# A change to a kernel

A Trainium2 kernel in raw Bass. Each change is traced through the code before it is run; then its result is given, and at the end why.

## The inputs

From the reference program:

~~~python
kernel_name = 'mk_adaln_d1_jaxref_r4_543b01'
~~~

The reference program's inputs, by name, type and shape:

~~~text
L0_attn_x: float32 [8, 512, 256]
L0_attn_norm_w: float32 [256]
L0_attn_W_in: float32 [256, 1024]
L0_attn_conv_w: float32 [512, 1, 4]
L0_attn_conv_b: float32 [512]
L0_attn_W_x: float32 [512, 96]
L0_attn_W_dt: float32 [64, 512]
L0_attn_b_dt: float32 [512]
L0_attn_A_log: float32 [512, 16]
L0_attn_D_skip: float32 [512]
L0_attn_W_out: float32 [512, 256]
L0_ffn_Wg: float32 [256, 8]
L0_ffn_gamma: float32 [8, 256]
L0_ffn_beta: float32 [8, 256]
L0_ffn_W1: float32 [8, 256, 1024]
L0_ffn_b1: float32 [8, 1024]
L0_ffn_W2: float32 [8, 1024, 256]
L0_ffn_b2: float32 [8, 256]
L0_c: float32 [8, 256]
L0_wmod: float32 [256, 1536]
~~~

## The kernel

This version passes the check below. Parts that the changes do not touch are left out, as marked.

~~~python
import concourse.bass as bass
from concourse import mybir
from contextlib import ExitStack
F32 = mybir.dt.float32
U32 = mybir.dt.uint32
I32 = mybir.dt.int32
ALU = mybir.AluOpType
ACT = mybir.ActivationFunctionType
AX = mybir.AxisListType
NB, L, D = 8, 512, 256
DIN, NS, R, K = 512, 16, 64, 4
E, F = 8, 1024
P = 128
NTOK = NB * L
CH = DIN // P
TI = L // P
# ... lines 17 to 21 left out
LATE = 8
LOOSE = (1, 3, 5)
BEGIN = 12
TILES = 2 * NTOK // P + E - 1
TABLES = ((0, 9), (9, 32), (41, TILES - 41))
# ... lines 27 to 35 left out
def adaln_kernel(nc, x, norm_w, W_in, conv_w, conv_b, W_x, W_dt, b_dt, A_log, D_skip, W_out,
# ... lines 37 to 39 left out
    mod_d = dram("mod_d", (NB, 6 * D))
# ... lines 41 to 44 left out
    with ctx:
# ... lines 46 to 54 left out
        Q = psum[:, 4:6, :]
        MOD_PS = psum[:, 1:4, :]
        YT = psum[:, 4:8, :]
        program(nc, ctx, sem, ident, tab, psum, T, dA, Q, MOD_PS, YT, mod_d, b_d, h_d, rows_d, out,
                x, norm_w, W_in, conv_w, conv_b, W_x, W_dt, b_dt, A_log, D_skip, W_out, Wg, cT, wmod,
                gamma, beta, W1, b1, W2, b2)
def program(nc, ctx, sem, ident, tab, PS, T, dA, Q, MOD_PS, YT, mod_d, b_d, h_d, rows_d, out,
            x, norm_w, W_in, conv_w, conv_b, W_x, W_dt, b_dt, A_log, D_skip, W_out, Wg, cT, wmod,
            gamma, beta, W1, b1, W2, b2):
    with ExitStack() as own:
# ... lines 65 to 89 left out
        w2_sb = sb("w2_sb", [P, E, FC, D])
# ... lines 91 to 95 left out
        sz = [home(3), sb("sz1", [P, CH, L])]
# ... lines 97 to 136 left out
        zeros = sb("zeros", [P, P])
        ones = sb("ones", [P, P])
# ... lines 139 to 171 left out
        m8 = w2_sb[0:NB, 3, :, :].rearrange("p k d -> p (k d)")[:, 0:6 * D]
# ... lines 173 to 175 left out
        xs_of = [xin[:, :, :], two_of(xc)[0], *two_of(u), *two_of(dt), *two_of(sz)]
        s_w = sem("weights_loaded")
# ... lines 178 to 184 left out
        s_id = sem("ident_steps")
# ... lines 186 to 192 left out
        s_m8 = sem("mod_rows_copied")
        s_modr = sem("mod_rows_ready")
        s_modst = sem("mod_stored")
# ... lines 196 to 199 left out
        s_x1st = sem("x_of_second_loaded")
# ... lines 201 to 216 left out
        s_zp = sem("z_ps")
        s_z = sem("z_ready")
# ... lines 219 to 300 left out
        Z0_PS = (PS[:, 6, :], PS[:, 7, :], Q[:, 1, :], Q[:, 0, :])
        BANK = (1, 0, 1, 0)
        XB, OB = 0, 1
# ... lines 304 to 365 left out
        def _(sp):
# ... lines 367 to 370 left out
            sp.dma_start(xs_of[1], x[L:2 * L, :].rearrange("(i p) d -> p i d", p=P)).then_inc(s_x1st, 16)
            for dst, src in ((nw[:, :], norm_w), (cw[:, :, :], conv_w), (cb[:, :], conv_b), (bdt[:, :], b_dt),
                             (dsk[:, :], D_skip), (aneg[:, :, :], A_log),
                             (wg[:, :, :], Wg.rearrange("(k p) n -> p k n", p=P))):
                sp.dma_start(dst, src).then_inc(s_w, 16)
            sp.wait_ge(s_modr, 1)
            sp.dma_start(mod_d[:, 0:2 * D], m8[:, 0:2 * D]).then_inc(s_modst, 16)
            sp.wait_ge(s_modst, 16)
# ... lines 379 to 389 left out
            def store_h(n):
                sp.wait_ge(s_h, n + 1)
                sp.dma_start(rows(h_d, n), hmod[:, :, :]).then_inc(s_hst, 16)
# ... lines 393 to 402 left out
            def load_gate(n):
                after(sp, s_sc, 16 * 2 * TI * n)
                for i in range(TI):
                    sp.dma_start(xrow[:, i, D + 2:XW], mod_d[n:n + 1, 5 * D:6 * D].to_broadcast([P, D])).then_inc(s_gl, 16)
            def load_brep(n, s):
# ... lines 408 to 410 left out
                sp.dma_start(brep[:, s % 4, :], b_d[bass.ds(n, 1), s, :].to_broadcast([P, L])).then_inc(s_br[s % 4], 16)
# ... lines 412 to 433 left out
            def tile_pieces(t, which):
                e = expert_of(t)
                for k in which:
# ... lines 437 to 439 left out
                    if slot_of(g) >= 3:
                        sp.wait_ge(s_zp, NB * CH)
# ... lines 442 to 449 left out
            def late_rows(t):
                i = t - BEGIN
                sp.wait_ge(s_tab, 2 if t < TABLES[2][0] else 3)
                sp.wait_ge(s_sc, 16 * (2 * TI * 6 if t < TABLES[2][0] else 2 * TI * NB + E + 1))
                if i >= XR:
                    sp.wait_ge(s_yin, t - XR + 1)
                elif i % XR == 0:
                    sp.wait_ge(s_yin, BEGIN - 1)
                elif i % XR == 3:
                    sp.wait_ge(s_yin, BEGIN)
                else:
                    sp.wait_ge(s_scan, NB * UNITS - NB * UNITS % RING + (2, 2, 3, 3, 4)[i])
                row = sp.value_load(tab[0:1, 1, t:t + 1], min_val=0, max_val=E * EROWS)
                sp.dma_start(xgl(t), rows_d[bass.ds(row, P), :]).then_inc(s_cx[i % XR], 16)
# ... lines 464 to 480 left out
            def prologue():
                sp.dma_start(**mod_rows(1, 0, 2, modp[:, :, :])).then_inc(s_modp, 16)
# ... lines 483 to 496 stand in the diff
                        load_mod(n - 1)
                    if has_r and s == 0:
# ... lines 499 to 532 left out
                    if has_r and s == 10:
                        store_h(n + 2)
# ... lines 535 to 545 left out
            def epilogue():
# ... lines 547 to 553 left out
                late_rows(BEGIN)
                sp.wait_ge(s_dBu, NB * UNITS)
                all_w2(5)
                for t in (BEGIN + 1, BEGIN + 2, BEGIN + 4):
                    late_rows(t)
                sp.wait_ge(s_dA, NB * UNITS)
                all_w2(4)
                late_w1(BEGIN + 1)
                sp.wait_ge(s_tr, NB * UNITS - TI)
# ... lines 563 to 571 stand in the diff
                    if t > BEGIN and t - 1 + XR < TILES:
                        late_rows(t - 1 + XR)
                sp.wait_ge(s_st, 16 * TILES)
# ... lines 575 to 577 left out
        def _(pool):
            pool.memset(mhalf[:, :], -0.5)
            pool.memset(mone[:, :], -1.0)
            pool.memset(ones[:, :], 1.0)
            pool.memset(used[:, :], 0.0)
            pool.memset(zeros[:, :], 0.0)
            for k in range(2):
                pool.memset(last_of[:, k:k + 1], float(TABLES[k][1] - 1))
            pool.memset(lower[:, :], 0.0).then_inc(s_id, 1)
# ... lines 587 to 593 left out
            pool.wait_ge(s_id, 1)
# ... lines 595 to 599 left out
            pool.memset(ident[:, :], 0.0).then_inc(s_id, 1)
            pool.wait_ge(s_id, 2)
            pool.affine_select(out=ident[:, :], in_=ident[:, :], compare_op=ALU.not_equal, fill=1.0, base=0,
                               pattern=[[-1, P]], channel_multiplier=1).then_inc(s_id, 1)
            pl1, pl, pr, ol = sem("pool_links_ln1"), sem("pool_links_mod"), sem("pool_links_rms"), sem("pool_links_o")
            def rstd_on(s, count, which, src, add, ready):
                nc.gpsimd.tensor_tensor(tmp[:, which, :], src, add, ALU.add).then_inc(s, 1)
                pool.wait_ge(s, count)
                return nc.gpsimd.tensor_tensor(rs[:, which, :], tmp[:, which, :], mhalf[:, 0:TI], ALU.pow).then_inc(ready, 1)
            def shift_on(s, count, which, ready):
                nc.gpsimd.tensor_tensor(nb[:, which, :], mv[:, which, :, 0], mone[:, 0:TI], ALU.mult).then_inc(s, 1)
                pool.wait_ge(s, count)
                nc.gpsimd.tensor_tensor(nb[:, which, :], nb[:, which, :], rs[:, which, :], ALU.mult).then_inc(ready, 1)
            def ln1(first, count, group):
                at = slice(first * TI, (first + count) * TI)
                many = slice(0, count * TI)
                pool.wait_ge(s_ln1, first + count)
                nc.gpsimd.tensor_tensor(tmp1[:, at], mv1[:, at, 1], eps[:, 0, many], ALU.add).then_inc(pl1, 1)
                nc.gpsimd.tensor_tensor(nb1[:, at], mv1[:, at, 0], mone[:, many], ALU.mult).then_inc(pl1, 1)
                pool.wait_ge(pl1, 3 * group + 2)
                nc.gpsimd.tensor_tensor(rs1[:, at], tmp1[:, at], mhalf[:, many], ALU.pow).then_inc(pl1, 1)
                pool.wait_ge(pl1, 3 * group + 3)
                nc.gpsimd.tensor_tensor(nb1[:, at], nb1[:, at], rs1[:, at], ALU.mult).then_inc(s_ln1r, 1)
            def p_mod(n):
# ... lines 624 to 626 left out
                nc.gpsimd.tensor_tensor(h, h, modp[:, 1, :].unsqueeze(1).to_broadcast([P, TI, D]), ALU.mult).then_inc(pl, 1)
                pool.wait_ge(pl, n)
                nc.gpsimd.tensor_tensor(h, h, modp[:, 0, :].unsqueeze(1).to_broadcast([P, TI, D]), ALU.add).then_inc(s_h, 1)
            def rms(n):
                pool.wait_ge(s_sq, n + 1)
                rstd_on(pr, n + 1, 3, ssq[:, :], eps[:, 0, 0:TI], s_rms)
            def gate(n, p, chunks=range(CH)):
                pool.wait_ge(s_zs, n + 1)
                for c in chunks:
                    pool.wait_ge(s_g, n * CH + c + 1)
                    nc.gpsimd.tensor_tensor(gT[:, c, :], gT[:, c, :], sz[p][:, c, :], ALU.mult).then_inc(s_gate, 1)
# ... lines 638 to 641 left out
            def o_scale(n):
                pool.wait_ge(s_x1n, n + 1)
                nc.gpsimd.tensor_tensor(xf[:, :, :], xf[:, :, :], modo[:, 2, :].unsqueeze(1).to_broadcast([P, TI, D]), ALU.mult).then_inc(ol, 1)
            def o_shift(n):
                pool.wait_ge(ol, 8 * n + 4)
                nc.gpsimd.tensor_tensor(xf[:, :, :], xf[:, :, :], modo[:, 1, :].unsqueeze(1).to_broadcast([P, TI, D]), ALU.add).then_inc(s_xfm, 1)
# ... lines 648 to 653 left out
            def base_gate(n):
# ... lines 655 to 657 left out
                nc.gpsimd.tensor_tensor(gated_rows(n), xf[:, :, :], modo[:, 3, :].unsqueeze(1).to_broadcast([P, TI, D]), ALU.mult).then_inc(ol, 1)
            def base_sum(n):
                pool.wait_ge(ol, 8 * n + 8)
                nc.gpsimd.tensor_tensor(x1[:, :, :], x1[:, :, :], gated_rows(n), ALU.add).then_inc(s_base, 1)
            def token_mask(n):
                pool.wait_ge(s_oh, n + 1)
                after(pool, s_cntp, n)
                nc.gpsimd.tensor_tensor(mask[:, :, :], ohs[:, 0, :, :], ohs[:, 1, :, :], ALU.add).then_inc(s_mask, 1)
            def positions(n):
# ... lines 667 to 673 left out
                nc.gpsimd.tensor_tensor(prod[:, :, 0:4], prod[:, :, 0:4], prod[:, :, 4:8], ALU.add).then_inc(s_pos, 1)
                pool.wait_ge(s_pos, 5 * n + 2)
                nc.gpsimd.tensor_tensor(prod[:, :, 0:2], prod[:, :, 0:2], prod[:, :, 2:4], ALU.add).then_inc(s_pos, 1)
                pool.wait_ge(s_pos, 5 * n + 3)
                nc.gpsimd.tensor_tensor(prod[:, :, 0], prod[:, :, 0], prod[:, :, 1], ALU.add).then_inc(s_pos, 1)
# ... lines 679 to 696 left out
            def pad_row():
# ... lines 698 to 701 left out
                nc.gpsimd.tensor_tensor(dq[:, :], cnt_sb[:, TI, :], pcol[:, :].to_broadcast([P, E]), ALU.add).then_inc(s_pad, 1)
# ... lines 703 to 718 left out
            def choose(k):
                first, count = TABLES[k]
# ... lines 721 to 726 left out
                if k < 2:
                    nc.gpsimd.tensor_tensor(taken[:, :], rk[:, :], last_of[:, k:k + 1].to_broadcast([P, E]), ALU.subtract).then_inc(s_took, 1)
                nc.gpsimd.tensor_tensor(sel(k), rk[:, :].unsqueeze(2).to_broadcast([P, E, count]),
                                        jrow[:, 0:count].unsqueeze(1).to_broadcast([P, E, count]), ALU.subtract).then_inc(s_sel, 1)
            def chosen(k):
                first, count = TABLES[k]
                pool.wait_ge(s_sel, 4 * k + 3)
                nc.gpsimd.tensor_tensor(sel(k), sel(k), av[:, :].unsqueeze(2).to_broadcast([P, E, count]), ALU.mult).then_inc(s_sel, 1)
                if k < 2:
# ... lines 736 to 738 left out
                    nc.gpsimd.tensor_tensor(used[:, :], used[:, :], taken[:, :], ALU.add).then_inc(s_took, 1)
            def tile_out(t):
# ... lines 741 to 744 left out
                pool.indirect_dma_start(out, bass.IndirectOffsetOnAxis(ap=idx[:, t % 2:t % 2 + 1], axis=0),
                                        ysb[:, :], None, bounds_check=NTOK - 1, oob_is_err=False, compute_op=ALU.add).then_inc(s_st, 16)
            def late_out(t):
# ... lines 748 to 751 left out
                pool.indirect_dma_start(out, bass.IndirectOffsetOnAxis(ap=token[:, i % XR:i % XR + 1], axis=0),
                                        ysl[:, i % YR, :], None, bounds_check=NTOK - 1, oob_is_err=False, compute_op=ALU.add).then_inc(s_st, 16)
# ... lines 754 to 763 left out
                    nc.gpsimd.tensor_tensor(dBu[:, i % RING, :], u[p][:, c, :], brep[:, s % 4, :], ALU.mult).then_inc(s_dBu, 1)
            def prologue():
                pool.wait_ge(s_csilu, 1)
# ... lines 767 to 776 stand in the diff
                    if has_o and s == 3:
                        inputs(n, p, s, has_o, (0, 1))
# ... lines 779 to 799 left out
                        gate(n - 1, 1 - p, (0, 1))
                    if 4 <= n <= 7 and s == (3 if n == 7 else 6):
# ... lines 802 to 807 stand in the diff
                        p_mod(n + 2)
                    if n == 7 and s == 9:
# ... lines 810 to 869 left out
        def _(act):
# ... lines 871 to 873 left out
            for dst, src in ((win[:, :, :], W_in.rearrange("(k p) n -> p k n", p=P)),
                             (wx[:, :, :], W_x.rearrange("(k p) n -> p k n", p=P)),
                             (wdt[:, :], W_dt), (wout[:, :, :], W_out.rearrange("(k p) n -> p k n", p=P))):
                act.dma_start(dst, src).then_inc(s_w, 16)
            def load_gate(n):
                act.wait_ge(s_sc, 16 * 2 * TI * n)
                for i in range(TI):
                    act.dma_start(xrow[:, i, D + 2:XW], mod_d[n:n + 1, 5 * D:6 * D].to_broadcast([P, D])).then_inc(s_gl, 16)
# ... lines 882 to 884 left out
            def mod_copy(j):
                act.wait_ge(s_modps, j + 1)
                nc.scalar.activation(m8[:, j * 512:(j + 1) * 512], MOD_PS[0:NB, j, :], ACT.Copy).then_inc(s_m8, 1)
            def decay_rates():
                nc.scalar.activation(aneg[:, :, :], aneg[:, :, :], ACT.Exp).then_inc(s_aexp, 1)
                act.wait_ge(s_aexp, 1)
                nc.scalar.activation(aneg[:, :, :], aneg[:, :, :], ACT.Copy, scale=-1.0).then_inc(s_aexp, 1)
# ... lines 892 to 897 left out
            def p_norm(n, src, group, at):
                act.wait_ge(s_ln1r, group + 1)
                after(act, s_hst, 16 * n)
                after(act, s_xn, n)
                for i in range(TI):
                    last = nc.scalar.activation(hmod[:, i, :], src[:, i, :], ACT.Identity, bias=nb1[:, at(i)], scale=rs1[:, at(i)])
                last.then_inc(s_hn, 1)
# ... lines 905 to 923 left out
            def norm_t(n, c):
                act.wait_ge(s_xntp, n + 1)
                nc.scalar.activation(xnT[:, c, :], Q[:, c, :], ACT.Copy, scale=nw[:, c:c + 1]).then_inc(s_xnt if c else s_xnt0, 1)
# ... lines 927 to 930 left out
            def z_in(n, p, c, first_use):
                act.wait_ge(s_zp, n * CH + c + 1)
                if first_use:
                    act.wait_ge(s_ln1, NB)
                nc.scalar.activation(sz[p][:, c, :], Q[:, BANK[c], :], ACT.Copy).then_inc(s_z, 1)
# ... lines 936 to 938 left out
            def silu_z(n, p):
                act.wait_ge(s_z, n * CH + CH)
                nc.scalar.activation(sz[p][:, :, :], sz[p][:, :, :], ACT.Silu).then_inc(s_zs, 1)
            def exps_again():
                nc.scalar.preload_act_table_set("natural_log_exp_and_others")
            def xd_copy(n):
                act.wait_ge(s_xdp, n + 1)
                after(act, s_bst, 16 * n)
                nc.scalar.activation(xd[:, :], Q[0:XD, XB, :], ACT.Copy).then_inc(s_xd, 1)
                act.wait_ge(s_xd, n + 1)
                act.dma_start(b_d[n:n + 1, :, :].rearrange("a s l -> (a s) l"), xd[R:R + NS, :]).then_inc(s_bst, 16)
            def c_copy(n, p):
                act.wait_ge(s_cp, n + 1)
                nc.scalar.activation(ct[:, p, :, :], Q[:, XB, 0:TI * XD].rearrange("p (i n) -> p i n", i=TI)[:, :, R + NS:XD],
                                     ACT.Copy).then_inc(s_c, 1)
# ... lines 954 to 966 left out
            def times_c(n, p, s, k):
# ... lines 968 to 971 left out
                nc.scalar.activation(hc[:, k, :], T[:, 1, :], ACT.Copy, scale=ct[:, p, DT + k, s:s + 1]).then_inc(s_hc, 1)
# ... lines 973 to 1006 left out
            def count_in(n):
# ... lines 1008 to 1010 left out
                nc.scalar.activation(cnt_sb[:, :, :], Q[:, XB, 0:(TI + 1) * E].rearrange("p (i e) -> p i e", e=E), ACT.Copy).then_inc(s_cnt, 1)
# ... lines 1012 to 1016 left out
            def rank_in(k, bank):
                act.wait_ge(s_rkp, k + 1)
                nc.scalar.activation(rk[:, :], Q[:, bank, 0:E], ACT.Copy).then_inc(s_rk, 1)
# ... lines 1020 to 1030 left out
            def table_in(k, bank):
                first, count = TABLES[k]
                act.wait_ge(s_tabp, k + 1)
                nc.scalar.activation(tab[0:1, :, first:first + count],
                                     Q[0:1, bank, 0:128].rearrange("p (a j) -> p a j", a=2)[:, :, 0:count], ACT.Copy).then_inc(s_tab, 1)
# ... lines 1036 to 1046 left out
            def tile_id(t):
                r = t % 2
                act.wait_ge(s_txp, t + 1)
                after(act, s_st, 16 * (t - 1))
                nc.scalar.activation(idx[:, r:r + 1], xg(t)[:, D + 1:D + 2], ACT.Copy).then_inc(s_idx, 1)
# ... lines 1052 to 1067 left out
            def tile_hin(t, half):
                r = t % 2
                act.wait_ge(s_thp, 2 * t + half + 1)
                if t >= LATE:
                    after(act, s_typ, t - 1)
                if t == LATE + 1:
                    act.wait_ge(s_hst, 16 * NB)
                bank = banks(t)[1 + half]
                for f in range(FC // 2):
# ... lines 1077 to 1082 stand in the diff
                for i in range(TI):
# ... lines 1084 to 1104 stand in the diff
                                         scale=cw[:, c, PAD:K]).then_inc(s_xi, 1)
# ... lines 1106 to 1114 stand in the diff
                conv_first(2)
# ... lines 1116 to 1126 stand in the diff
                        act.wait_ge(s_dtp, c + 1)
# ... lines 1128 to 1150 stand in the diff
                        o_xhat(n - 1, (2 * s - 26, 2 * s - 25))
# ... lines 1152 to 1164 stand in the diff
                        softplus_exp(n + 1, 1 - p, 3)
                    if has_p and s == 15:
                        z_in(n + 1, 1 - p, 3, not has_o)
                    if has_p and s == 10:
                        c_copy(n + 1, 1 - p)
                    if s == 7:
                        silu_z(n, p)
                        if has_p:
# ... lines 1173 to 1178 stand in the diff
                        norm(n + 1, (2, 3))
                    if n in (3, 7) and s == 1:
                        one_hots(n // 4)
# ... lines 1182 to 1198 left out
                    if n == 7 and s == 12:
                        tile_hin(LATE + 2, 1)
# ... lines 1201 to 1210 left out
                    if n == 7 and s == 15:
                        tile_hin(LATE + 3, 1)
                    decays(n, p, s, (3,), has_o)
                    if has_p and s == 9:
                        xd_copy(n + 1)
                    times_c_before(n, p, s, 1, has_o)
                    if has_p and s == 2:
                        norm_t(n + 1, 0)
                    if has_p and s in (3, 4, 5, 6):
                        conv_in(n + 1, 1 - p, s - 3, XB)
                    if n == 7 and s in (4, 5):
                        tile_hin(LATE, s - 4)
                    if has_o and s == 10:
                        scores_in(n - 1)
                    if 4 <= n <= 6 and s == 0:
                        tile_hin(t - 1, 1)
                    if has_p and s == 11:
                        softplus_in(n + 1, 1 - p, 1, not has_o)
                    if n == 7 and s == 11:
                        tile_hin(LATE + 2, 0)
# ... lines 1231 to 1236 left out
                    if n == 7 and s == 14:
                        tile_hin(LATE + 3, 0)
                    if has_r and s == 14:
                        squares(n + 2, range(TI))
                    if n == 6 and s == 15:
                        tile_hin(t + 1, 0)
                        tile_hin(t + 1, 1)
            def epilogue():
# ... lines 1245 to 1256 left out
                rank_in(2, OB)
                one_hots(2)
                table_in(2, XB)
# ... lines 1260 to 1265 stand in the diff
                last = nc.tensor.matmul(PS[:, 0, :], c0[:, k, :], wmod_sb[:, k, 0:2 * D], start=(k == 0), stop=(k == DC - 1))
            last.then_inc(s_m0, 1)
            pe.wait_ge(s_csilu, 1)
# ... lines 1269 to 1275 left out
            pe.wait_ge(s_id, 3)
# ... lines 1277 to 1292 left out
            def in_proj_z(n, c):
                if c < 2:
                    pe.wait_ge(s_dtr, (n - 1) * CH + c + 3)
                else:
                    pe.wait_ge(s_z, n * CH + c - 1)
# ... lines 1298 to 1300 left out
                last.then_inc(s_zp, 1)
# ... lines 1302 to 1349 left out
            def out_proj(n, projected, i):
                if i == 0:
                    after(pe, s_xnt, projected)
                    pe.wait_ge(s_hload, 16 * (n + 1))
                if i == 2:
                    pe.wait_ge(s_opr, 2 * n + 1)
                at = slice((i % 2) * D, (i % 2 + 1) * D)
                nc.tensor.matmul(Q[:, OB, at], ident[:, :], hres[:, i, :], start=True, stop=False)
                for c in range(CH):
                    if i == 0:
                        pe.wait_ge(s_gate, n * CH + c + 1)
                    last = nc.tensor.matmul(Q[:, OB, at], gT[:, c, i * P:(i + 1) * P], wout[:, c, :], start=False, stop=(c == CH - 1))
                last.then_inc(s_op, 1)
# ... lines 1363 to 1368 left out
            def scores(n):
                pe.wait_ge(s_xft, n + 1)
                for i in range(TI):
                    for c in range(DC):
# ... lines 1373 to 1385 stand in the diff
                for c in range(CH):
                    for k in range(DC):
# ... lines 1388 to 1392 left out
                def z_first(c):
                    for k in range(DC):
                        last = nc.tensor.matmul(Z0_PS[c], win[:, k, DIN + c * P:DIN + (c + 1) * P], xnT[:, k, :],
                                                start=(k == 0), stop=(k == DC - 1))
                    last.then_inc(s_zp, 1)
                for c in range(3):
                    z_first(c)
                for c in range(CH):
                    pe.wait_ge(s_xc0, c + 1)
                    last = nc.tensor.matmul(Q[0:XD, XB, :], wx[:, c, :], xc[0][:, c, :],
# ... lines 1403 to 1410 left out
                z_first(3)
            def counts(n):
                pe.wait_ge(s_mask, n + 1)
                at = Q[:, XB, 0:(TI + 1) * E].rearrange("p (i e) -> p i e", e=E)
                nc.tensor.matmul(at, ones[0:1, :], cnt_sb[0:1, TI, :].unsqueeze(1).to_broadcast([1, TI + 1, E]),
# ... lines 1416 to 1421 left out
            def rank(k, bank):
                pe.wait_ge(s_av, k + 1)
                at = Q[:, bank, 0:E]
                nc.tensor.matmul(at, lower[:, :], av[:, :], start=True, stop=False, skip_group_check=True)
                for e in range(E - 1):
                    last = nc.tensor.matmul(at[:, e + 1:], ones[:, :], av[:, e:e + 1].to_broadcast([P, E - 1 - e]),
                                            start=False, stop=(e == E - 2), skip_group_check=True)
                last.then_inc(s_rkp, 1)
            def table(k, bank):
                first, count = TABLES[k]
# ... lines 1432 to 1517 left out
            def body(n, p, has_o, has_p, has_r):
                t = 2 * (n - 3)
                def last_y():
                    pe.wait_ge(s_z, (n + 1) * CH)
# ... lines 1522 to 1526 left out
                for s in range(NS):
# ... lines 1528 to 1534 left out
                    if has_p and s == 1:
                        if has_o:
                            pe.wait_ge(s_g, n * CH)
                        else:
                            pe.wait_ge(s_z, CH)
# ... lines 1540 to 1594 left out
                    if 3 <= n <= 6 and s == 14:
                        pe.wait_ge(s_z, (n + 1) * CH + 3)
# ... lines 1597 to 1599 left out
                        tile_h(LATE + 3, 1)
                    if 3 <= n <= 5 and s == 15:
# ... lines 1602 to 1610 stand in the diff
                    states(n, s, 1)
                    states(n, s, 3)
# ... lines 1613 to 1633 left out
                    if has_o and s in (2, 3, 4, 5):
                        if n in (3, 7) and s == 2:
                            pe.wait_ge(s_tab, n // 4 + 1)
                        out_proj(n - 1, n + 2 if has_p else n + 1, s - 2)
# ... lines 1638 to 1660 left out
                    if 3 <= n <= 5 and s == 14:
                        pe.wait_ge(s_z, (n + 2) * CH)
# ... lines 1663 to 1665 left out
                    if n == 6 and s == 14:
                        tile_h(t + 1, 0)
                        pe.wait_ge(s_z, (n + 2) * CH)
                        tile_h(t + 1, 1)
                    if n == 6 and s == 15:
# ... lines 1671 to 1676 stand in the diff
                pe.wait_ge(s_yin, BEGIN)
                pe.wait_ge(s_txt, BEGIN + 1)
                y_t(NB - 1)
                first(BEGIN, 1)
# ... lines 1681 to 1694 stand in the diff
                    if t == 22:
                        scores(NB - 1)
                    if t == 24:
                        pe.wait_ge(s_scr, NB)
                        counts(NB - 1)
                    if t == 26:
                        rank(2, OB)
                    if t == 29:
                        pe.wait_ge(s_cnt, NB)
                        table(2, XB)
# ... lines 1705 to 1707 left out
        def _(dve):
            own_o = sem("dve_links_o")
            count = [0]
            def link(ins, n):
                ins.then_inc(own_o, 1)
                count[0] += 1
                dve.wait_ge(own_o, n * O_LINKS + count[0])
            def counted(o_links):
                assert count == [o_links], count
                count[0] = 0
            m6 = m8.rearrange("p (m d) -> p m d", m=6)
            setup = sem("dve_setup")
            steps = [0]
            def then(ins):
                steps[0] += 1
                ins.then_inc(setup, 1)
                dve.wait_ge(setup, steps[0])
            def clamped(m):
                a, b = m8n[:, 0, :], m8n[:, 1, :]
                then(nc.vector.tensor_scalar(a, m6[:, m, :], -1.0, None, ALU.mult))
                then(nc.vector.tensor_tensor(a, a, m6[:, m, :], ALU.max))
                then(nc.vector.tensor_scalar(b, m6[:, m, :], 0.0, 2.0, ALU.is_ge, ALU.mult))
                then(nc.vector.tensor_scalar(b, b, -1.0, None, ALU.add))
                then(nc.vector.tensor_scalar(a, a, 0.25, None, ALU.max))
                return nc.vector.tensor_tensor(m6[:, m, :], a, b, ALU.mult)
# ... lines 1733 to 1742 left out
            def x_stats(n):
                if n >= 2:
                    dve.wait_ge(s_xst, 16 * (NB - 2))
                if n >= 1:
                    dve.wait_ge(s_ln1, n)
                for i in range(TI):
                    last = nc.vector.bn_stats(bs[:, 0, i, :], xs_of[n][:, i, :])
                then(last)
                carrier()
                for i in range(TI):
                    last = nc.vector.bn_aggr(mv1[:, n * TI + i, :], bs[:, 0, i, :])
                last.then_inc(s_ln1, 1)
            def conv(n, p, c, bank):
                dve.wait_ge(s_xi, n * CH + c + 1)
                for k in range(PAD):
# ... lines 1758 to 1760 left out
                    nc.vector.scalar_tensor_tensor(xc[p][:, c, late:], Q[:, bank, 0:L - late], cw[:, c, k:k + 1], xc[p][:, c, late:],
                                                   ALU.mult, ALU.add).then_inc(s_tap, 1)
            def dt_sum(n, p):
                dve.wait_ge(s_sp, n)
                nc.vector.tensor_tensor(dt[p][:, :, :], dt[p][:, :, :], u[p][:, :, :], ALU.add).then_inc(s_dt, 1)
# ... lines 1766 to 1768 left out
            def scan(n, s, c):
# ... lines 1770 to 1776 left out
                nc.vector.tensor_tensor_scan(hs[s % 2][:, c, :], dA[:, i % DA_RING, :], dBu[:, (n * UNITS + i) % RING, :], 0.0,
                                             ALU.mult, ALU.add).then_inc(s_scan, 1)
            def add_y(n, p, s, i):
# ... lines 1780 to 1784 left out
                else:
                    dve.wait_ge(s_y, DT * (n * NS + s - 1) + i + 1)
                    ins = nc.vector.scalar_tensor_tensor(y[p][:, i, :], T[:, 0, :], c_s, y[p][:, i, :], ALU.mult, ALU.add)
                ins.then_inc(s_y, 1)
            def o_skip(n, p):
                dve.wait_ge(s_yT, n + 1)
                dve.wait_ge(s_acc, 2 * NS * (n + 1))
                for c in range(CH):
                    def by_tile(v):
                        return v.rearrange("p (i t) -> p i t", i=TI)
                    nc.vector.scalar_tensor_tensor(by_tile(gT[:, c, :]), by_tile(xc[p][:, c, :]), dsk[:, c:c + 1],
                                                   YT[:, :, c * P:(c + 1) * P], ALU.mult, ALU.add).then_inc(s_g, 1)
            def o_resid_half(n, half):
# ... lines 1798 to 1803 left out
                nc.vector.tensor_tensor(x1[:, at, :], projected, x1[:, at, :], ALU.add).then_inc(s_opr, 1)
# ... lines 1805 to 1810 left out
            def o_scores(n):
                dve.wait_ge(s_scp, n + 1)
                nc.vector.tensor_copy(sc[:, :, :], Q[:, XB, 0:TI * E].rearrange("p (i e) -> p i e", i=TI)).then_inc(s_scr, 1)
# ... lines 1814 to 1830 left out
            def o_base(n):
                dve.wait_ge(s_ve, n + 1)
                after(dve, s_sc, 16 * 2 * TI * n)
                link(nc.vector.tensor_scalar(vd[:, 2, :], vd[:, 1, :], 1.0, None, ALU.add), n)
# ... lines 1835 to 1837 left out
            def tile_xin(t):
# ... lines 1839 to 1842 left out
                for k in range(DC):
                    last = nc.vector.tensor_scalar(xgT[:, k, :], banks(t)[0][:, k * P:(k + 1) * P], cols[:, r, FC + k:FC + k + 1],
                                                   cols[:, r, FC + DC + k:FC + DC + k + 1], ALU.mult, ALU.add)
# ... lines 1846 to 1851 left out
            def prologue():
                dve.wait_ge(s_xin, 16)
                x_stats(0)
                dve.wait_ge(s_m0, 1)
                for half in range(2):
                    dve.wait_ge(s_hn0, half + 1)
                    h = hmod[:, 2 * half:2 * half + 2, :]
                    then(nc.vector.scalar_tensor_tensor(h, PS[:, 0, D:2 * D].unsqueeze(1).to_broadcast([P, 2, D]), 1.0, h, ALU.add, ALU.mult))
                    nc.vector.tensor_tensor(h, PS[:, 0, 0:D].unsqueeze(1).to_broadcast([P, 2, D]), h, ALU.add).then_inc(s_h0, 1)
# ... lines 1861 to 1874 stand in the diff
                for c in range(CH):
                    dve.wait_ge(s_xi, c + 1)
                    for k in range(PAD):
                        late = PAD - k
                        if k > 0:
# ... lines 1880 to 1887 stand in the diff
                        nc.vector.tensor_scalar(dt[0][:, c, :], X0_PS[:, (c + 2) % CH, :], bdt[:, c:c + 1], 0.0, ALU.add, ALU.max).then_inc(s_relu0, 1)
                    dve.wait_ge(s_relu0, 2 * half + 2)
                    at = slice(2 * half, 2 * half + 2)
                    dve.wait_ge(s_sp0, half + 1)
                    nc.vector.tensor_tensor(dt[0][:, at, :], dt[0][:, at, :], u[0][:, at, :], ALU.add).then_inc(s_dt0, 1)
                    dve.wait_ge(s_dt0, half + 1)
                    nc.vector.tensor_tensor(u[0][:, at, :], dt[0][:, at, :], xc[0][:, at, :], ALU.mult).then_inc(s_u0, 1)
            def body(n, p, has_o, has_p, has_r):
# ... lines 1896 to 1904 left out
                for s in range(NS):
# ... lines 1906 to 1922 left out
                        tile_yin(t - 1)
                    add_y(n, p, s, 1)
# ... lines 1925 to 1930 stand in the diff
                        conv(n + 1, 1 - p, s - 2, XB)
                    if has_o and s == 3:
# ... lines 1933 to 1947 left out
            def late_xin(t):
# ... lines 1949 to 1952 left out
                for k in range(DC):
                    at = bass.ds(e * DC + k, 1)
                    last = nc.vector.tensor_scalar(xgT_of[t % 2][:, k, :], xl(t)[:, k, :], gam[:, at], bet[:, at], ALU.mult, ALU.add)
                last.then_inc(s_txt, 1)
            def late_hin(t):
# ... lines 1958 to 1960 left out
                for f in range(FC):
                    last = nc.vector.tensor_scalar(hT_late[t % 2][:, f, :], hl(t)[:, f, :], b1_sb[:, bass.ds(e * FC + f, 1)], 0.0,
                                                   ALU.add, ALU.max)
                last.then_inc(s_th, 2)
            def late_yin(t):
# ... lines 1966 to 1971 left out
                nc.vector.tensor_tensor(ysl[:, i % YR, :], PS[:, 6 + t % 2, 0:D],
                                        b2_sb[:, bass.ds(e, 1), :].rearrange("p a d -> p (a d)"), ALU.add).then_inc(s_yb, 1)
# ... lines 1974 to 1976 left out
            def epilogue():
# ... lines 1978 to 1988 left out
                for t in range(BEGIN + 2, TILES):
                    late_hin(t)
# ... lines 1991 to 1999 stand in the diff
                        o_stats(NB - 1)
                    if t == 23:
# ... lines 2002 to 2044 left out
~~~

## The check

Each version is built for the chip and then run in the instruction-level simulator with its race detector on. The run must end, and the outputs must be finite and agree with the reference within bounds. A version can fail by a data race, a semaphore race, a deadlock, NaN or inf, wrong values, a read of memory that it has not written, or a refusal by the build. The simulator fills memory that was never written with NaN and refuses most reads of bytes that still belong to an earlier tile.

## Change 1, to the kernel above

~~~diff
--- before.py
+++ after.py
@@ -483,14 +483,16 @@
                 for n in range(2, NB):
                     sp.dma_start(xs_of[n], rows(x, n)).then_inc(s_xst, 16)
                 store_h(0)
-                sp.wait_ge(s_modr, 2)
-                sp.dma_start(mod_d[:, 2 * D:6 * D], m8[:, 2 * D:6 * D]).then_inc(s_modst, 16)
-                sp.wait_ge(s_modst, 32)
-                store_h(1)
             def body(n, p, has_o, has_p, has_r):
                 t = 2 * (n - 3)
                 for s in range(NS):
                     load_brep(n, s)
+                    if n == 0 and s == 0:
+                        store_h(1)
+                    if n == 0 and s == 3:
+                        sp.wait_ge(s_modr, 2)
+                        sp.dma_start(mod_d[:, 2 * D:6 * D], m8[:, 2 * D:6 * D]).then_inc(s_modst, 16)
+                        sp.wait_ge(s_modst, 32)
                     if n >= 2 and s == 0:
                         store_base(n - 2)
                     if n >= 1 and s == 0:
@@ -563,9 +565,9 @@
                 all_w2(6)
                 sp.wait_ge(s_tr, NB * UNITS)
                 all_w2(7)
+                late_rows(BEGIN + 3)
                 late_w1(BEGIN + 2)
                 sp.dma_start(b2_sb, b2.to_broadcast([P, E * D])).then_inc(s_b2, 16)
-                late_rows(BEGIN + 3)
                 for t in range(BEGIN, TILES):
                     if BEGIN < t and t + 2 < TILES:
                         late_w1(t + 2)
@@ -767,10 +769,9 @@
                 nc.gpsimd.tensor_tensor(c0, ones[:, :].unsqueeze(1).to_broadcast([P, DC, P]), cts[:, :, 0:1].to_broadcast([P, DC, P]),
                                         ALU.mult).then_inc(s_cb, 1)
                 ln1(0, 1, 0)
+                rms(0)
                 ln1(1, 1, 1)
-                rms(0)
                 p_mod(1)
-                ln1(2, 2, 2)
             def body(n, p, has_o, has_p, has_r):
                 t = 2 * (n - 3)
                 for s in range(NS):
@@ -802,6 +803,8 @@
                         tile_out(t - 1)
                     if has_p and s == 0:
                         rms(n + 1)
+                    if not has_o and s == 5:
+                        ln1(2, 2, 2)
                     if not has_o and s == 12:
                         ln1(4, 4, 3)
                     if has_r and s == 6:
@@ -1077,6 +1080,9 @@
                     g = half * (FC // 2) + f
                     last = nc.scalar.activation(hT(t)[:, g, :], bank[:, f * P:(f + 1) * P], ACT.Relu, bias=cols[:, r, g:g + 1])
                 last.then_inc(s_th, 1)
+            def z_first(c):
+                act.wait_ge(s_zp, c + 1)
+                nc.scalar.activation(sz[0][:, c, :], Z0_PS[c], ACT.Copy).then_inc(s_z, 1)
             def prologue():
                 act.wait_ge(s_xin, 16)
                 act.wait_ge(s_ln1r, 1)
@@ -1084,21 +1090,17 @@
                     ins = nc.scalar.activation(hmod[:, i, :], xin[:, i, :], ACT.Identity, bias=nb1[:, i:i + 1], scale=rs1[:, i:i + 1])
                     if i % 2:
                         ins.then_inc(s_hn0, 1)
-                mod_copy(0)
                 for half in range(2):
                     act.wait_ge(s_h0, half + 1)
                     for i in (2 * half, 2 * half + 1):
                         last = nc.scalar.activation(xn[:, i, :], hmod[:, i, :], ACT.Square, scale=float(D) ** -0.5, accum_out=ssq[:, i:i + 1])
                 last.then_inc(s_sq, 1)
-                mod_copy(1)
-                mod_copy(2)
+                for j in range(3):
+                    mod_copy(j)
                 norm(0)
                 act.wait_ge(s_w, 16 * 11)
                 act.wait_ge(s_xntp, 1)
                 nc.scalar.activation(xnT[:, 1, :], Q[:, 1, :], ACT.Copy, scale=nw[:, 1:2]).then_inc(s_xnt, 1)
-                act.wait_ge(s_x1st, 16)
-                p_norm(1, xs_of[1], 1, lambda i: slice(TI + i, TI + i + 1))
-                act.wait_ge(s_w, 16 * 11)
                 def conv_first(c):
                     act.wait_ge(s_xip, c + 1)
                     nc.scalar.activation(xc[0][:, c, :], X0_PS[:, c, :], ACT.Identity, bias=cb[:, c:c + 1],
@@ -1106,9 +1108,6 @@
                 def silu_first(c):
                     act.wait_ge(s_tap, PAD * (c + 1))
                     nc.scalar.activation(xc[0][:, c, :], xc[0][:, c, :], ACT.Silu).then_inc(s_xc0, 1)
-                def z_first(c):
-                    act.wait_ge(s_zp, c + 1)
-                    nc.scalar.activation(sz[0][:, c, :], Z0_PS[c], ACT.Copy).then_inc(s_z, 1)
                 conv_first(0)
                 conv_first(1)
                 silu_first(0)
@@ -1116,11 +1115,11 @@
                 silu_first(1)
                 conv_first(3)
                 silu_first(2)
-                act.wait_ge(s_modst, 32)
+                act.wait_ge(s_x1st, 16)
+                p_norm(1, xs_of[1], 1, lambda i: slice(TI + i, TI + i + 1))
                 silu_first(3)
                 exps_again()
                 xd_copy(0)
-                z_first(0)
                 decay_rates()
                 for half in range(2):
                     for c in (2 * half, 2 * half + 1):
@@ -1128,23 +1127,22 @@
                         nc.scalar.activation(u[0][:, c, :], X0_PS[:, (c + 2) % CH, :], ACT.Abs, bias=bdt[:, c:c + 1]).then_inc(s_act, 1)
                         act.wait_ge(s_act, 2 * c + 1)
                         nc.scalar.activation(u[0][:, c, :], u[0][:, c, :], ACT.Exp, scale=-1.0).then_inc(s_act, 1)
+                    if half == 1:
+                        c_copy(0, 0)
                     act.wait_ge(s_act, 4 * half + 4)
                     nc.scalar.activation(u[0][:, 2 * half:2 * half + 2, :], u[0][:, 2 * half:2 * half + 2, :], ACT.Ln,
                                          bias=1.0).then_inc(s_sp0, 1)
-                c_copy(0, 0)
-                for c in range(1, CH):
-                    z_first(c)
             def body(n, p, has_o, has_p, has_r):
                 t = 2 * (n - 3)
                 for s in range(NS):
                     decays(n, p, s, (0,), has_o)
                     if 4 <= n <= 6 and s == 0:
                         tile_hin(t - 1, 0)
-                    if n >= 3 and s == 8:
-                        tile_hin(t if n < 7 else LATE + 1, 0)
-                    if n >= 3 and s == 9:
-                        tile_hin(t if n < 7 else LATE + 1, 1)
-                        tile_id(t if n < 7 else LATE + 1)
+                    if 3 <= n <= 6 and s == 8:
+                        tile_hin(t, 0)
+                    if 3 <= n <= 6 and s == 9:
+                        tile_hin(t, 1)
+                        tile_id(t)
                     if has_p and s == 12:
                         softplus_exp(n + 1, 1 - p, 0)
                     if has_o and s in (13, 14):
@@ -1152,13 +1150,21 @@
                     if has_o and s == 13:
                         count_in(n - 1)
                     decays(n, p, s, (1,), has_o)
-                    if n in (3, 7) and s == 0:
-                        rank_in(n // 4, XB)
+                    if not has_o and s == 0:
+                        for c in range(1, CH):
+                            z_first(c)
+                    if not has_o and s == 1:
+                        act.wait_ge(s_modst, 32)
+                        z_first(0)
                     times_c_before(n, p, s, 0, has_o)
                     if has_p and s == 1:
                         norm(n + 1, (0, 1))
                     if has_p and s == 3:
                         norm_t(n + 1, 1)
+                    if n == 7 and s in (8, 9):
+                        tile_hin(LATE + 1, s - 8)
+                    if n == 7 and s == 9:
+                        tile_id(LATE + 1)
                     if has_p and s == 12:
                         softplus_exp(n + 1, 1 - p, 1)
                     if has_p and s == 13:
@@ -1173,6 +1179,8 @@
                             silu_x(n + 1, 1 - p)
                         exps_again()
                     decays(n, p, s, (2,), has_o)
+                    if n in (3, 7) and s == 0:
+                        rank_in(n // 4, XB)
                     if not has_o and s == 0:
                         squares(1, range(TI))
                     if has_p and s == 1:
@@ -1260,6 +1268,11 @@
             sequences(prologue, body, epilogue)
         @block.tensor
         def _(pe):
+            def warm_up(count):
+                for i in range(count):
+                    nc.tensor.matmul(PS[:, 7, :], zeros[:, :], ones[:, :].unsqueeze(1).to_broadcast([P, TI, P]), start=True, stop=True)
+            pe.wait_ge(s_id, 1)
+            warm_up(3)
             pe.wait_ge(s_ct, 32)
             pe.wait_ge(s_cb, 1)
             for k in range(DC):
@@ -1373,13 +1386,10 @@
                         last = nc.tensor.matmul(Q[:, XB, i * E:(i + 1) * E], xfT[:, c, i * P:(i + 1) * P], wg[:, c, :],
                                                 start=(c == 0), stop=(c == DC - 1))
                 last.then_inc(s_scp, 1)
-            def warm_up(count):
-                for i in range(count):
-                    nc.tensor.matmul(PS[:, 7, :], zeros[:, :], ones[:, :].unsqueeze(1).to_broadcast([P, TI, P]), start=True, stop=True)
             def prologue():
-                warm_up(8)
+                warm_up(3)
                 norm_t(0)
-                warm_up(2)
+                warm_up(1)
                 pe.wait_ge(s_w, 16 * 11)
                 pe.wait_ge(s_m8, 3)
                 pe.wait_ge(s_xn0, 1)
@@ -1602,9 +1612,6 @@
                         tile_h(t + 1, 1)
                     if n == 6 and s == 15:
                         tile_y(t + 1, 0)
-                    if n in (2, 6) and s == 15:
-                        pe.wait_ge(s_z, (n + 2) * CH)
-                        rank(n // 4, XB)
                     if n == 7 and s == 15:
                         tile_y(LATE + 3, 1)
                         late_x(BEGIN)
@@ -1671,6 +1678,9 @@
                         tile_y(t + 1, 1)
                     if s > 0:
                         add_up(n, s, 1)
+                    if n in (2, 6) and s == 15:
+                        pe.wait_ge(s_z, (n + 2) * CH)
+                        rank(n // 4, XB)
             def epilogue():
                 late_x(BEGIN + 1)
                 pe.wait_ge(s_cnt, NB - 1)
@@ -1681,14 +1691,16 @@
                 first(BEGIN + 1)
                 late_x(BEGIN + 2)
                 second(BEGIN)
+                out_proj(NB - 1, NB, 0)
+                out_proj(NB - 1, NB, 1)
                 for t in range(BEGIN + 2, TILES):
                     if t + 1 < TILES:
                         late_x(t + 1)
                     first(t)
                     second(t - 1)
-                    if t in (14, 16):
-                        out_proj(NB - 1, NB, t - 14)
-                        out_proj(NB - 1, NB, t - 13)
+                    if t == 15:
+                        out_proj(NB - 1, NB, 2)
+                        out_proj(NB - 1, NB, 3)
                     if t == 20:
                         pe.wait_ge(s_opr, 2 * NB)
                         xf_t(NB - 1)
@@ -1861,14 +1873,10 @@
                     if half == 1:
                         dve.wait_ge(s_h0, 2)
                         nc.vector.memset(spare[:, :], 0.0).then_inc(s_h, 1)
+                dve.wait_ge(s_x1st, 16)
+                x_stats(1)
                 dve.wait_ge(s_m8, 1)
                 nc.vector.tensor_scalar(m6[:, 1, :], m6[:, 1, :], 1.0, None, ALU.add).then_inc(s_modr, 1)
-                dve.wait_ge(s_x1st, 16)
-                x_stats(1)
-                dve.wait_ge(s_m8, 3)
-                then(clamped(2))
-                then(nc.vector.tensor_scalar(m6[:, 4, :], m6[:, 4, :], 1.0, None, ALU.add))
-                clamped(5).then_inc(s_modr, 1)
                 dve.wait_ge(s_w, 16 * 11)
                 dve.wait_ge(s_xntp, 1)
                 nc.vector.tensor_scalar(xnT[:, 0, :], Q[:, 0, :], nw[:, 0:1], None, ALU.mult).then_inc(s_xn0, 1)
@@ -1880,8 +1888,10 @@
                             dve.wait_ge(s_tap, c * PAD + k)
                         nc.vector.scalar_tensor_tensor(xc[0][:, c, late:], X0_PS[:, c, 0:L - late], cw[:, c, k:k + 1],
                                                        xc[0][:, c, late:], ALU.mult, ALU.add).then_inc(s_tap, 1)
-                x_stats(2)
-                x_stats(3)
+                dve.wait_ge(s_m8, 3)
+                then(clamped(2))
+                then(nc.vector.tensor_scalar(m6[:, 4, :], m6[:, 4, :], 1.0, None, ALU.add))
+                clamped(5).then_inc(s_modr, 1)
                 for half in range(2):
                     for c in (2 * half, 2 * half + 1):
                         dve.wait_ge(s_act, 2 * c + 1)
@@ -1925,6 +1935,8 @@
                     next_scan(s, 3)
                     if has_o and s == 0:
                         o_skip(n - 1, 1 - p)
+                    if not has_o and s in (1, 2):
+                        x_stats(s + 1)
                     if not has_o and s in (7, 8, 9, 10):
                         x_stats(s - 3)
                     if has_p and s in (2, 3, 4, 5):
@@ -1991,9 +2003,9 @@
                     if t + 2 < TILES:
                         late_xin(t + 2)
                     late_yin(t - 1)
-                    if t == 15:
+                    if t == 14:
                         o_resid_half(NB - 1, 0)
-                    if t == 17:
+                    if t == 16:
                         o_resid_half(NB - 1, 1)
                         o_resid(NB - 1)
                     if t == 20:
~~~

### Trace

1. The hunks in order.
 - SP: the `mod_d[:, 2 * D:6 * D]` store and `store_h(1)` leave the prologue. `store_h(1)` goes to n=0 s=0 and the store to n=0 s=3. `late_rows(BEGIN + 3)` goes ahead of `late_w1(BEGIN + 2)`.
 - Pool: `rms(0)` goes ahead of `ln1(1, 1, 1)`, and `ln1(2, 2, 2)` moves to n=0 s=5.
 - ACT: the `z_first` definition is hoisted. `mod_copy(0)` and `p_norm(1)` come later. `c_copy(0, 0)` goes ahead of the second Ln. `wait_ge(s_modst, 32)` leaves the prologue. `z_first(1..3)` goes to n=0 s=0, and `z_first(0)` with the wait to s=1. Tile 9 intake and `rank_in` shift slots.
 - PE: warm-ups move to the start on PS bank 7. `rank` moves to the end of s=15. `out_proj(7, 0..1)` goes before the late loop and pieces 2, 3 to t=15.
 - DVE: `x_stats(1)` goes ahead of the first `s_modr`. The clamps come after the conv taps. `x_stats(2), (3)` move to n=0 s=1, 2. The `o_resid_half` calls move to t=14 and t=16.

2. PE warm-up: does it read unwritten bytes? It waits `s_id` 1, which `pool.memset(lower...)` increments after the `ones` and `zeros` memsets. Each Q7 core goes through its own share of those memsets in order, and the instruction with the increment is complete only when all eight cores are done, so `s_id` = 1 covers both. Operands are [P,128] and [P,4,128], with a 512-column fp32 output in one bank. It is legal, and nobody reads bank 7 before `z_first(1)` starts its own group.

3. Pool prologue: can `rms(0)` ahead of `ln1(1)` block? `rms(0)` waits `s_sq` 1. ACT gives that after `s_h0` 2, which DVE gives from `s_m0` and `s_hn0`. `s_hn0` needs only `s_ln1r` 1, from `ln1(0, 1, 0)`. No cycle. For `ln1(1, 1, 1)`, `pl1` stands at 3, rises to 5, and the wait is 3+2=5. It agrees.

4. DVE and Pool statistics: at n=0 s=1 and 2, `x_stats(2)` and `x_stats(3)` bring `s_ln1` to 4. `ln1(2, 2, 2)` at Pool s=5 waits `s_ln1` 4 and `pl1` 8. `x_stats(4)` to `(7)` still come at s=7..10, and `ln1(4, 4, 3)` at s=12. Order and group numbers hold. The slot of `p_norm(2)` on ACT is left out.

5. SP at n=0: can the wait at ACT s=1 starve? ACT waits `s_modst` 32. SP must pass `load_brep(0, 0..3)`, `store_h(1)` with `s_h` 2, and `s_modr` 2. The four brep loads use slots 0..3 for the first time, though the waits inside `load_brep` are left out. `s_h` is 1 from the `spare` memset and 2 from `p_mod(1)`, fed by `p_norm(1)` in the ACT prologue. `s_modr` 2 comes from `clamped(5)` in the DVE prologue. None of these needs ACT s=1, so no deadlock shows. PE at s=1 waits `s_z` CH=4, and ACT reaches 4 after `z_first(0)`.

6. What did the removed ACT wait protect? Before the change, `act.wait_ge(s_modst, 32)` stood ahead of all four `z_first` calls. The SP store it covers reads `m8[:, 2 * D:6 * D]`, that is, columns 512..1535. `m8` is `w2_sb[0:NB, 3, :, :]` flattened, columns 0..1535 of 8*256=2048 floats. `z_first(c)` writes `sz[0][:, c, :]`, and `sz = [home(3), sb("sz1", [P, CH, L])]`, also 4*512=2048 floats per partition.

7. Is `home(3)` expert 3 of `w2_sb`? The definition of `home` is left out. Three printed facts point to it: the argument 3 equals the expert that `m8` takes, the sizes match at 2048 floats, and the only memory-related wait ahead of writes to `sz[0]` was the one for the store of `m8`. The epilogue also loads experts one by one through `all_w2` only after waits such as `s_dBu` and `s_dA`, which fits experts' bytes serving as working buffers. Under that reading, c=0 is columns 0..511, c=1 is 512..1023, c=2 is 1024..1535 and c=3 is 1536..2047.

8. Run it. ACT n=0 s=0: `for c in range(1, CH): z_first(c)` waits only `s_zp` 2, 3, 4, then writes partitions 0..7 among others at columns 512..2047. The store of columns 512..1535 is issued at SP s=3 after `s_modr` 2. Its completion is `s_modst` 32, which ACT waits for only at s=1, ahead of `z_first(0)`. The piece that got the wait, c=0, covers columns 0..511, whose store was already complete at `s_modst` 16. Pieces c=1 and c=2 cover exactly the bytes of the second store and have no wait for it.

9. Is there another path that orders them? `z_first(1)` follows `decays(0, ...)`, which presumably follows DVE's `s_dt0`, after `clamped(5)`. That would order the DVE writes of `m8` before ACT's write, but not the DMA read. `s_zp` comes from PE, which waits for nothing of the store. SP issues the store only after its `load_brep` calls and `store_h(1)`, and none of its printed waits includes `s_z`. So the DMA read of `m8` and the ACT write of `sz[0]` are unordered both ways: a race whatever the timing. If the write lands first, mod rows 2 to 5 would be z values.

10. Remaining places. `c_copy(0, 0)` reads bank 4 after `s_cp` 1, and PE's `z_first(3)` into that bank is in partly hidden code. It only runs earlier than before. `out_proj(7, 0)` starts with an `ident` matmul into bank 5 before its `s_gate` wait, and `YT` covers banks 4..7. `second(BEGIN)` in front of it writes bank 6, also in `YT`, so an `s_g` wait is plausible there, but the lines are hidden. `out_proj(7, 2)` at t=15 waits `s_opr` 15, which DVE gives at its t=14 after `late_yin(13)`. PE's `second(13)` is at t=14, so no cycle. `rank` and `rank_in` keep their `s_z` and `s_rkp` pairing. `late_rows(15)` waits `s_yin` BEGIN, which no later SP load printed here feeds.

11. Weighing. Semaphore counts and progress hold on the printed lines. The strongest finding is steps 8 and 9: ACT writes pieces 1 and 2 of `sz[0]` while the `mod_d` store may still read, or not yet have read, the same bytes of `m8`. It rests on `home(3)` being expert 3 of `w2_sb`, supported by the old position of the wait. Wrong values could follow, but the race detector should meet the unordered pair first. The forecast is a data race.

Verdict before the run: it fails with a data race (chance of passing: 19 in 100).

### Result

The version failed with a data race.

~~~text
RaceCondition: Single-core race (core 0)
WRITE(w2_sb) without proper synchronization with prior op READ(w2_sb) that updates mod_stored to 32, but this WRITE only waited on mod_stored >= 16. The prior op is SDMA packets on HWDGE queue of SP (qSPDynamicHW) engines 0,1,2,3,4,5,6,7 (#28 on engine 0).
Prior Instruction I-87 :  SP DMACopy wait:S[mod_rows_ready]>=2 out=[dt.float32@mod_d_set+512:[[1536, 8], [1, 1024]]] in=[dt.float32@w2_sb_set+6656:[[16384, 8], [1, 1024]]] queue=qSPDynamicHW mode=Copy oob_is_err=True cce_op=AluOpType.bypass single_packet=False ant_dge_precooked=True  update:S[mod_stored]+=16
Current Instruction I-5994 : ACT Activation wait:S[z_ps]>=2 out=[dt.float32@w2_sb_set+6656:[[16384, 128], [1, 512]]] in=[dt.float32@psum_set+3584:[[4096, 128], [1, 512]], 0, 1, 0] func=ActivationFunctionType.Copy  update:S[z_ready]++1
~~~

## Trying a fix

Steps 6 to 9 found this fault. The prior op is the second `mod_d` store, reading `w2_sb` from 6656 and raising `mod_stored` to 32; the writer is `z_first(1)`, waiting `z_ps` 2 with only `mod_stored` 16 known. Pieces 1 and 2 both need 32; pieces 0 and 3 do not.

~~~diff
--- before.py
+++ after.py
@@ -1152,9 +1152,10 @@
                     decays(n, p, s, (1,), has_o)
                     if not has_o and s == 0:
-                        for c in range(1, CH):
+                        for c in (0, 3):
                             z_first(c)
                     if not has_o and s == 1:
                         act.wait_ge(s_modst, 32)
-                        z_first(0)
+                        for c in (1, 2):
+                            z_first(c)
                     times_c_before(n, p, s, 0, has_o)
                     if has_p and s == 1:
~~~

Piece 0 overlaps only the first store, whose count of 16 the message shows as already waited on; piece 3 lies past `m8`. Pieces 1 and 2 now follow the full 32. The four increments of `s_z` still finish at s=1, before `silu_z(0)`, and the wait keeps its place, so progress should hold. Banks 7 and 5 stay occupied until s=1; a left-out PE wait or another fault of this large change remains possible. Chance of passing: 73 in 100.

The patched version deadlocked.

~~~text
DeadlockException: Deadlock detected!
simulate(): machine quiescent with 17 timeline(s) still parked — deadlock:
  Core 0: ACT waits for PE, PE waits for ACT.
  Core 0: ACT is stuck at I-6967 (Activation, kernel.py:1022): table_rank_ps (Sem200) is 0 and must be >= 1. PE I-10641 (Matmult, kernel.py:1438) would add 1, but comes 12 instructions after I-10628, where PE is stuck; 2 more instructions would add to it.
  Core 0: PE is stuck at I-10628 (Matmult, kernel.py:1350): last_tile_times_c (Sem164) is 95 and must be >= 96. ACT I-6972 (Activa
~~~

### A second try, on top of the first

The data race is gone; a deadlock that it hid now shows. ACT stands in `rank_in(0, XB)` at n=3 s=0 with `table_rank_ps` at 0. PE stands 12 instructions before the `rank` matmul that raises it, needing `last_tile_times_c` 96 while 95 is reached. The message is cut at ACT I-6972, five instructions after the stuck I-6967 and likely the 96th, from `times_c_before(n, p, s, 1, has_o)`, which follows `rank_in`. The PE wait likely lies in `add_up(n, s, 1)`. The change moved `rank(n // 4, XB)` behind that call, so each engine waits for the other. `rank` has to precede that PE wait, or `rank_in` has to follow the last product. Restoring only the PE place keeps the later ACT slot and cures n=6 with n=7 alike, without touching the order of ACT's products.

~~~diff
--- before.py
+++ after.py
@@ -1614,4 +1614,7 @@
                     if n == 6 and s == 15:
                         tile_y(t + 1, 0)
+                    if n in (2, 6) and s == 15:
+                        pe.wait_ge(s_z, (n + 2) * CH)
+                        rank(n // 4, XB)
                     if n == 7 and s == 15:
                         tile_y(LATE + 3, 1)
@@ -1680,7 +1683,4 @@
                     if s > 0:
                         add_up(n, s, 1)
-                    if n in (2, 6) and s == 15:
-                        pe.wait_ge(s_z, (n + 2) * CH)
-                        rank(n // 4, XB)
             def epilogue():
                 late_x(BEGIN + 1)
~~~

PE now issues `rank` ahead of `states` and `add_up`, as in the passing kernel, so `rank_in` can finish and ACT goes on to the 96th product. ACT reads the ranks only one decay and one product later than it did there, and `one_hots` still follows at s=1. No count changes. The remaining risk lies in later moves the run has not reached: the tile 9 intake at n=7 and `out_proj` ahead of the late loop. Chance of passing: 72 in 100.

The patched version passed the check.

The simulator bears out both fixes together; the patched version was not run on a chip. The pass is a cure: pieces 1 and 2 now follow the full count, and `rank` precedes PE's wait for the last product. The first patch alone ended the race but left the deadlock. Given up are pieces 1 and 2 at s=0 and the later place of `rank` on PE; `rank_in` keeps its new slot. Placing PE's wait in `add_up` was a guess at left-out lines.

## Why change 1 failed

The rule for the race is the Trainium skill's, in its DMA page: a DMA's data is known done only at its full completion increment. Before the change, `act.wait_ge(s_modst, 32)` stood ahead of all four `z_first` calls. A chip is exposed too: a late read would store z values in `mod_d`; how often that happens was not measured.

The deadlock has another rule. Each engine passes its waits in program order, so two engines deadlock when each stands in a wait whose increment the other issues only behind its own wait. Before the change PE issued `rank` ahead of `states(n, s, 1)` and `add_up(n, s, 1)`, so `rank_in` could finish before ACT's last product was needed. Behind them, `rank` waits for a product that ACT issues only after `rank_in`. No timing opens that cycle. The Trainium skill's page on hangs names an unsatisfiable set of semaphore waits as a usual cause.

The trace in hindsight. The forecast was right, by the right cause; steps 8 and 9 decided it and hold. Step 7's inference about `home(3)` is settled by the offset: 6656 = 3*8*256 + 512.

The trace missed the second fault. Step 10 checks that `rank` and `rank_in` keep their `s_z` and `s_rkp` pairing, which is true, but not their places among the other waits of PE and ACT. Step 11's finding that progress holds is therefore contradicted by the deadlock at n=3 s=0. The printed lines did show `rank` moving behind `add_up(n, s, 1)` while `rank_in` stayed ahead of `times_c_before(n, p, s, 1, has_o)`.

Step 1 is loose: three warm-ups now stand at the start of PE's program, but `warm_up(3)` and `warm_up(1)` stay in the prologue in place of 8 and 2. Steps 5 and 10 rest partly on left-out lines; the moves that step 10 doubts, `out_proj` before the late loop and `c_copy(0, 0)` ahead of the second Ln, stay in the patched version, and the check accepts them there.

To carry over. When a wait is moved along with one piece of a split write, map every piece's columns onto the aliased buffer that the waited DMA reads, and check that the wait precedes the pieces that overlap it. When a producer moves later on its engine, check also that no wait it now stands behind needs, directly or through other engines, something that its consumer's engine issues only after it has waited for that producer.
